# Start-up and tail rework: grouped weight loads, weight conversion shared by two engines, k-outer first product, last store in halves

A Trainium2 kernel in raw Bass, reviewed for correctness before it was run.

## The reference

~~~python
import numpy as np
import jax
import jax.numpy as jnp
def _softmax(x, axis=-1):
    return jax.nn.softmax(x, axis=axis)
def _gelu(x):
    return jax.nn.gelu(x, approximate=True)
def _silu(x):
    return jax.nn.silu(x)
def _sigmoid(x):
    return jax.nn.sigmoid(x)
def _layernorm(x, axis=-1, eps=1e-05):
    m = jnp.mean(x, axis=axis, keepdims=True)
    v = jnp.var(x, axis=axis, keepdims=True)
    return (x - m) / jnp.sqrt(v + eps)
def _scatter_add(tgt, idx, src, axis=0):
    return tgt.at[idx].add(src)
def _segment_sum(src, seg, n):
    return jax.ops.segment_sum(src, seg, n)
kernel_name = 'mk_adaln_ffn_d1_seqx_r4_237bf5'
def setup_inputs(seed: int=0):
    np.random.seed(seed)
    _w = jnp.asarray
    def _rec_inputs():
        import jax
        import jax.numpy as jnp
        _rk = jax.random.key(seed)
        x = -7.109e-05 + 0.9999 * jax.random.normal(jax.random.fold_in(_rk, 1), (128, 64, 1024), jnp.float32)
        _lenS = 64 - jax.random.randint(jax.random.fold_in(_rk, 7), (128,), 0, max(1, 64 // 4) + 1, jnp.int32)
        _lenS2 = 64 - jax.random.randint(jax.random.fold_in(_rk, 8), (128,), 0, max(1, 64 // 4) + 1, jnp.int32)
        itok_B_0_15 = jax.random.randint(jax.random.fold_in(_rk, 11), (128,), 0, 16, jnp.int32)
        return (x, itok_B_0_15)
    x, itok_B_0_15 = _rec_inputs()
    def _L0_cond_setup():
        import jax, jax.numpy as jnp
        import numpy as np
        B, C, T = (64, 64, 1024)
        S, D = (16, 64)
        key = jax.random.key(seed)
        k1, k2, k3 = jax.random.split(key, 3)
        x = jax.random.normal(k1, (B, C, T), dtype=jnp.float32)
        condition = jax.random.randint(k2, (B,), 0, S, dtype=jnp.int64)
        bound = float(np.sqrt(6.0 / C))
        weights = jax.random.uniform(k3, (S, C, D), dtype=jnp.float32, minval=-bound, maxval=bound)
        return {'x': x, 'condition': condition, 'weights': weights}
    _L0_cond_all = _L0_cond_setup()
    _L0_cond_in = {k: v for k, v in _L0_cond_all.items() if k in ('weights',)}
    del _L0_cond_all
    def _L0_ffn_setup():
        import jax, jax.numpy as jnp
        import numpy as np
        B, S, IN, OUT = (4, 512, 1024, 1024)
        key = jax.random.key(seed)
        k_x, k_w, k_s, k_b = jax.random.split(key, 4)
        x = jax.random.normal(k_x, (B, S, IN), dtype=jnp.float16)
        w_q = jax.random.randint(k_w, (IN, OUT), -128, 128, dtype=jnp.int32).astype(jnp.int8)
        scale = (jax.random.uniform(k_s, (OUT,), dtype=jnp.float32) * 0.02 + 0.001).astype(jnp.float16)
        bias = jax.random.normal(k_b, (OUT,), dtype=jnp.float16)
        return {'x': x, 'w_q': w_q, 'scale': scale, 'bias': bias}
    _L0_ffn_all = _L0_ffn_setup()
    _L0_ffn_in = {k: v for k, v in _L0_ffn_all.items() if k in ('w_q', 'scale', 'bias')}
    del _L0_ffn_all
    return {'x': x, 'itok_B_0_15': itok_B_0_15, 'L0_cond_weights': _L0_cond_in['weights'], 'L0_ffn_w_q': _L0_ffn_in['w_q'], 'L0_ffn_scale': _L0_ffn_in['scale'], 'L0_ffn_bias': _L0_ffn_in['bias']}
def reference(x, itok_B_0_15, L0_cond_weights, L0_ffn_w_q, L0_ffn_scale, L0_ffn_bias):
    import jax
    import jax.numpy as jnp
    def _L0_cond_ref(x, condition, weights):
        import jax, jax.numpy as jnp
        import numpy as np
        B, C, T = (64, 64, 1024)
        S, D = (16, 64)
        W = weights[condition]
        return jnp.einsum('bct,bcd->bdt', x, W)
    def _L0_ffn_ref(x, w_q, scale, bias):
        import jax, jax.numpy as jnp
        import numpy as np
        B, S, IN, OUT = (4, 512, 1024, 1024)
        w = w_q.astype(jnp.float16) * scale[None, :]
        out = jnp.einsum('bsi,io->bso', x, w)
        return out + bias
    x = x + _L0_ffn_ref(_L0_cond_ref(x, itok_B_0_15, L0_cond_weights), L0_ffn_w_q, L0_ffn_scale, L0_ffn_bias)
    return x
_drawn_inputs = setup_inputs
def setup_inputs(seed=0):
    import zlib
    import numpy as np
    out = dict(_drawn_inputs(seed))
    spreads = {}
    factors = {}
    for name, (base, spread) in spreads.items():
        noise = np.random.default_rng([zlib.crc32(name.encode()), seed]).standard_normal(out[name].shape)
        drawn = base * np.exp(spread * noise) if base else spread * noise
        out[name] = jnp.asarray(drawn.astype(out[name].dtype))
    for name, factor in factors.items():
        out[name] = (out[name] * factor).astype(out[name].dtype)
    return out
~~~

## The kernel before

This version passed the check below.

~~~python
import concourse.bass as bass
from concourse import mybir
from contextlib import ExitStack
def cond_ffn_residual(
    nc: bass.Bass,
    x: bass.AP,
    cond: bass.AP,
    cond_w: bass.AP,
    w_q_words: bass.AP,
    scale: bass.AP,
    bias: bass.AP,
    out: bass.AP,
):
    fp32 = mybir.dt.float32
    fp32r = mybir.dt.float32r
    fp16 = mybir.dt.float16
    int8 = mybir.dt.int8
    int32 = mybir.dt.int32
    ALU = mybir.AluOpType
    ACT = mybir.ActivationFunctionType
    P = 128
    B, C, T = x.shape
    S, _, D = cond_w.shape
    O = bias.shape[0]
    BP = P // C
    PAIRS = B // BP
    KT = T // P
    NH = 512
    HALVES = O // NH
    KQ = NH // P
    YB = KT // KQ
    SLOTS = 4
    ROUNDS = PAIRS // SLOTS
    YS = 2
    DMA = 16
    x_pairs = x.rearrange("(n b) c t -> n (b c) t", b=BP)
    out_pairs = out.rearrange("(n b) d o -> n (b d) o", b=BP)
    cond_w_rows = cond_w.rearrange("s c d -> (s c) d")
    ctx = ExitStack()
    with ctx:
        def sb(name, shape, dt):
            return ctx.enter_context(nc.sbuf_tensor(name, shape, dt))
        def pb(name, shape, dt):
            return ctx.enter_context(nc.psum_tensor(name, shape, dt))
        def sem(name):
            return ctx.enter_context(nc.semaphore(name))
        cond_sb = sb("cond_sb", [1, B], int32)
        wq_words = sb("wq_words", [P, KT, O // 4], int32)
        wq_sb = wq_words[:, :, :].bitcast(int8)
        wq16 = sb("wq16", [P, KT, O], fp16)
        w16 = sb("w16", [P, KT, O], fp16)
        w = sb("w", [P, KT, O], fp32r)
        scale_bc = sb("scale_bc", [P, O], fp16)
        bias_bc = sb("bias_bc", [P, O], fp16)
        xs = [sb(f"xs{s}", [P, T], fp32) for s in range(SLOTS)]
        cw = [sb(f"cw{s}", [P, BP * D], fp32) for s in range(SLOTS)]
        res = [sb(f"res{s}", [P, O], fp32) for s in range(SLOTS)]
        y_hi = [sb(f"y_hi{s}", [P, KT, P], fp32r) for s in range(YS)]
        y_lo = [sb(f"y_lo{s}", [P, KT, P], fp32r) for s in range(YS)]
        y_ps = [pb(f"y_ps{q}", [P, KQ, P], fp32) for q in range(YB)]
        z_ps = [[pb(f"z_ps{s}_{h}", [P, NH], fp32) for h in range(HALVES)] for s in range(YS)]
        s_cond = sem("cond_loaded")
        s_scale = sem("scale_loaded")
        s_bias = sem("bias_loaded")
        s_wq = [sem(f"wq_loaded{k}") for k in range(KT)]
        s_wq16 = sem("wq16_ready")
        s_w16 = sem("w16_ready")
        s_w = sem("w_ready")
        s_x = [sem(f"x_loaded{s}") for s in range(SLOTS)]
        s_cw = [sem(f"cw_loaded{s}") for s in range(SLOTS)]
        s_zero = sem("cw_zeroed")
        s_y = sem("y_bank_done")
        s_yhi = sem("y_hi_ready")
        s_ylo = sem("y_lo_ready")
        s_z = sem("z_half_done")
        s_xb = sem("x_plus_bias_ready")
        s_res = sem("result_half_ready")
        s_out = [sem(f"out_stored{s}") for s in range(SLOTS)]
        block = ctx.enter_context(nc.Block())
        def rounds(eng, body):
            body(0, True, False)
            with eng.Fori(1, ROUNDS - 1) as r:
                body(r, False, False)
            body(ROUNDS - 1, False, True)
        @block.sync
        def _(sp):
            sp.dma_start(cond_sb[:, :], cond.rearrange("(a b) -> a b", a=1)).then_inc(s_cond, DMA)
            def load(pair, s):
                sp.dma_start(xs[s][:, :], x_pairs[bass.ds(pair, 1), :, :].rearrange("a p t -> (a p) t")
                             ).then_inc(s_x[s], DMA)
                for b in range(BP):
                    c = sp.value_load(cond_sb[0:1, bass.ds(pair * BP + b, 1)], min_val=0, max_val=S - 1)
                    sp.dma_start(cw[s][b * C:(b + 1) * C, b * D:(b + 1) * D],
                                 cond_w_rows[bass.ds(c * C, C), :]).then_inc(s_cw[s], DMA)
            sp.dma_start(xs[0][:, :], x_pairs[0, :, :]).then_inc(s_x[0], DMA)
            sp.wait_ge(s_cond, DMA)
            sp.wait_ge(s_zero, SLOTS)
            for b in range(BP):
                c = sp.value_load(cond_sb[0:1, b:b + 1], min_val=0, max_val=S - 1)
                sp.dma_start(cw[0][b * C:(b + 1) * C, b * D:(b + 1) * D],
                             cond_w_rows[bass.ds(c * C, C), :]).then_inc(s_cw[0], DMA)
            for s in range(1, SLOTS):
                load(s, s)
            def body(r, first, last):
                for s in range(SLOTS):
                    pair = r * SLOTS + s
                    if not last:
                        sp.wait_ge(s_y, YB * (pair + 1))
                        sp.wait_ge(s_xb, pair + 1)
                        load(pair + SLOTS, s)
                    sp.wait_ge(s_res, HALVES * (pair + 1))
                    sp.dma_start(out_pairs[bass.ds(pair, 1), :, :].rearrange("a p o -> (a p) o"),
                                 res[s][:, :]).then_inc(s_out[s], DMA)
            rounds(sp, body)
            for s in range(SLOTS):
                sp.wait_ge(s_out[s], DMA * ROUNDS)
        @block.gpsimd
        def _(pool):
            pool.wait_ge(s_bias, DMA)
            def body(r, first, last):
                for s in range(SLOTS):
                    pair = r * SLOTS + s
                    pool.wait_ge(s_x[s], DMA * (r + 1))
                    if not first:
                        pool.wait_ge(s_out[s], DMA * r)
                    nc.gpsimd.tensor_tensor(res[s][:, :], xs[s][:, :], bias_bc[:, :], ALU.add
                                            ).then_inc(s_xb, 1)
            rounds(pool, body)
        @block.scalar
        def _(act):
            act.dma_start(scale_bc[:, :], scale.rearrange("(a o) -> a o", a=1).to_broadcast([P, O])
                          ).then_inc(s_scale, DMA)
            for k in range(KT):
                act.dma_start(wq_words[:, k, :], w_q_words[k * P:(k + 1) * P, :]).then_inc(s_wq[k], DMA)
            act.dma_start(bias_bc[:, :], bias.rearrange("(a o) -> a o", a=1).to_broadcast([P, O])
                          ).then_inc(s_bias, DMA)
            for k in range(KT):
                act.wait_ge(s_wq[k], DMA)
                nc.scalar.activation(wq16[:, k, :], wq_sb[:, k, :], ACT.Copy).then_inc(s_wq16, 1)
            def body(r, first, last):
                for s in range(SLOTS):
                    pair = r * SLOTS + s
                    if not first or s >= YS:
                        act.wait_ge(s_z, HALVES * (pair - YS + 1))
                    for q in range(YB):
                        act.wait_ge(s_y, YB * pair + q + 1)
                        nc.scalar.activation(y_hi[s % YS][:, q * KQ:(q + 1) * KQ, :], y_ps[q][:, :, :], ACT.Copy
                                             ).then_inc(s_yhi, 1)
            rounds(act, body)
        @block.vector
        def _(dve):
            for s in range(SLOTS):
                nc.vector.memset(cw[s][:, :], 0.0).then_inc(s_zero, 1)
            dve.wait_ge(s_scale, DMA)
            for k in range(KT):
                dve.wait_ge(s_wq16, k + 1)
                nc.vector.tensor_tensor(w16[:, k, :], wq16[:, k, :], scale_bc[:, :], ALU.mult
                                        ).then_inc(s_w16, 1)
                dve.wait_ge(s_w16, k + 1)
                nc.vector.tensor_copy(w[:, k, :], w16[:, k, :]).then_inc(s_w, 1)
            def split(pair, s, first):
                if not (first and s < YS):
                    dve.wait_ge(s_z, HALVES * (pair - YS + 1))
                for q in range(YB):
                    dve.wait_ge(s_yhi, YB * pair + q + 1)
                    ks = slice(q * KQ, (q + 1) * KQ)
                    nc.vector.tensor_tensor(y_lo[s % YS][:, ks, :], y_ps[q][:, :, :],
                                            y_hi[s % YS][:, ks, :].bitcast(fp32), ALU.subtract
                                            ).then_inc(s_ylo, 1)
            split(0, 0, True)
            def body(r, first, last):
                for s in range(SLOTS):
                    pair = r * SLOTS + s
                    if not (last and s == SLOTS - 1):
                        split(pair + 1, (s + 1) % SLOTS, first and s < SLOTS - 1)
                    dve.wait_ge(s_xb, pair + 1)
                    for h in range(HALVES):
                        dve.wait_ge(s_z, HALVES * pair + h + 1)
                        nc.vector.tensor_tensor(res[s][:, h * NH:(h + 1) * NH], z_ps[s % YS][h][:, :],
                                                res[s][:, h * NH:(h + 1) * NH], ALU.add
                                                ).then_inc(s_res, 1)
            rounds(dve, body)
        @block.tensor
        def _(pe):
            def stage1(pair, s, r, first):
                pe.wait_ge(s_x[s], DMA * (r + 1))
                pe.wait_ge(s_cw[s], BP * DMA * (r + 1))
                if not first:
                    pe.wait_ge(s_ylo, YB * pair)
                for q in range(YB):
                    for k in range(KQ):
                        t = (q * KQ + k) * P
                        last = nc.tensor.matmul(y_ps[q][:, k, :], xs[s][:, t:t + P], cw[s][:, :],
                                                start=True, stop=True)
                    last.then_inc(s_y, 1)
            def stage2(pair, s, first, first_pair):
                pe.wait_ge(s_yhi, YB * (pair + 1))
                pe.wait_ge(s_ylo, YB * (pair + 1))
                if not (first and s < YS):
                    pe.wait_ge(s_res, HALVES * (pair - YS + 1))
                for h in range(HALVES):
                    for k in range(KT):
                        if first_pair and h == 0:
                            pe.wait_ge(s_w, k + 1)
                        for part in (y_hi, y_lo):
                            last = nc.tensor.matmul(z_ps[s % YS][h][:, :],
                                                    part[s % YS][:, k, :],
                                                    w[:, k, h * NH:(h + 1) * NH],
                                                    start=(k == 0 and part is y_hi),
                                                    stop=(k == KT - 1 and part is y_lo))
                    last.then_inc(s_z, 1)
            stage1(0, 0, 0, True)
            def body(r, first, last):
                for s in range(SLOTS):
                    pair = r * SLOTS + s
                    if not (last and s == SLOTS - 1):
                        stage1(pair + 1, (s + 1) % SLOTS, r + (s + 1) // SLOTS, False)
                    stage2(pair, s, first, first and s == 0)
            rounds(pe, body)
_INS = ['x', 'itok_B_0_15', 'L0_cond_weights', 'L0_ffn_w_q', 'L0_ffn_scale', 'L0_ffn_bias']
_OUTS = [((128, 64, 1024), 'float32')]
def kernel(**inputs):
    import numpy as _np
    import concourse.bacc as _bacc
    from concourse import mybir as _mybir
    from concourse.bass_utils import run_bass_kernel_spmd as _run
    nc = _bacc.Bacc("TRN2", target_bir_lowering=False, num_devices=1)
    arrays, args = {}, []
    for name in _INS:
        a = _np.ascontiguousarray(inputs[name])
        if a.dtype == _np.int8:
            a = a.view(_np.int32)
        arrays[f"in_{name}_dram"] = a
        args.append(nc.dram_tensor(f"in_{name}_dram", a.shape, _mybir.dt.from_np(a.dtype), kind="ExternalInput").ap())
    for i, (shape, dtype) in enumerate(_OUTS):
        dt = _mybir.dt.from_np(_np.dtype(dtype))
        args.append(nc.dram_tensor(f"out_{i}_dram", shape, dt, kind="ExternalOutput").ap())
    cond_ffn_residual(nc, *args)
    r = _run(nc, [arrays], core_ids=[0])
    got = tuple(r.results[0][f"out_{i}_dram"] for i in range(len(_OUTS)))
    return got[0]
~~~

## The change

The change shortens the serial stretches at both ends of the kernel. The int8 weights arrive in four two-tile DMAs instead of eight, and the activation loads for slots 1 to 3 are held back until the weights have landed. The final fp16 to fp32r copy of the weights is shared, even tiles on VectorE and odd tiles on GpSimd, and the first pair's product runs k-outer so that each weight tile is used for both output halves as soon as it is ready. The last pair is stored half by half, so the first half's store overlaps the second half's add.

~~~diff
--- before.py
+++ after.py
@@ -30,12 +30,14 @@
     KQ = NH // P
     YB = KT // KQ
     SLOTS = 4
     ROUNDS = PAIRS // SLOTS
+    WG = 2
     YS = 2
     DMA = 16
     x_pairs = x.rearrange("(n b) c t -> n (b c) t", b=BP)
     out_pairs = out.rearrange("(n b) d o -> n (b d) o", b=BP)
+    wq_tiles = w_q_words.rearrange("(k p) o -> p k o", p=P)
     cond_w_rows = cond_w.rearrange("s c d -> (s c) d")
     ctx = ExitStack()
     with ctx:
         def sb(name, shape, dt):
@@ -61,12 +63,13 @@
         z_ps = [[pb(f"z_ps{s}_{h}", [P, NH], fp32) for h in range(HALVES)] for s in range(YS)]
         s_cond = sem("cond_loaded")
         s_scale = sem("scale_loaded")
         s_bias = sem("bias_loaded")
-        s_wq = [sem(f"wq_loaded{k}") for k in range(KT)]
+        s_wq = [sem(f"wq_loaded{g}") for g in range(KT // WG)]
         s_wq16 = sem("wq16_ready")
         s_w16 = sem("w16_ready")
-        s_w = sem("w_ready")
+        s_w_even = sem("w_even_ready")
+        s_w_odd = sem("w_odd_ready")
         s_x = [sem(f"x_loaded{s}") for s in range(SLOTS)]
         s_cw = [sem(f"cw_loaded{s}") for s in range(SLOTS)]
         s_zero = sem("cw_zeroed")
         s_y = sem("y_bank_done")
@@ -74,8 +77,9 @@
         s_ylo = sem("y_lo_ready")
         s_z = sem("z_half_done")
         s_xb = sem("x_plus_bias_ready")
         s_res = sem("result_half_ready")
+        s_tail = sem("last_pair_stored")
         s_out = [sem(f"out_stored{s}") for s in range(SLOTS)]
         block = ctx.enter_context(nc.Block())
         def rounds(eng, body):
             body(0, True, False)
@@ -98,8 +102,9 @@
             for b in range(BP):
                 c = sp.value_load(cond_sb[0:1, b:b + 1], min_val=0, max_val=S - 1)
                 sp.dma_start(cw[0][b * C:(b + 1) * C, b * D:(b + 1) * D],
                              cond_w_rows[bass.ds(c * C, C), :]).then_inc(s_cw[0], DMA)
+            sp.wait_ge(s_wq[-1], DMA)
             for s in range(1, SLOTS):
                 load(s, s)
             def body(r, first, last):
                 for s in range(SLOTS):
@@ -107,16 +112,27 @@
                     if not last:
                         sp.wait_ge(s_y, YB * (pair + 1))
                         sp.wait_ge(s_xb, pair + 1)
                         load(pair + SLOTS, s)
-                    sp.wait_ge(s_res, HALVES * (pair + 1))
-                    sp.dma_start(out_pairs[bass.ds(pair, 1), :, :].rearrange("a p o -> (a p) o"),
-                                 res[s][:, :]).then_inc(s_out[s], DMA)
+                    if last and s == SLOTS - 1:
+                        for h in range(HALVES):
+                            sp.wait_ge(s_res, HALVES * pair + h + 1)
+                            o = slice(h * NH, (h + 1) * NH)
+                            sp.dma_start(out_pairs[pair, :, o], res[s][:, o]).then_inc(s_tail, DMA)
+                    else:
+                        sp.wait_ge(s_res, HALVES * (pair + 1))
+                        sp.dma_start(out_pairs[bass.ds(pair, 1), :, :].rearrange("a p o -> (a p) o"),
+                                     res[s][:, :]).then_inc(s_out[s], DMA)
             rounds(sp, body)
-            for s in range(SLOTS):
+            for s in range(SLOTS - 1):
                 sp.wait_ge(s_out[s], DMA * ROUNDS)
+            sp.wait_ge(s_out[SLOTS - 1], DMA * (ROUNDS - 1))
+            sp.wait_ge(s_tail, DMA * HALVES)
         @block.gpsimd
         def _(pool):
+            for k in range(1, KT, 2):
+                pool.wait_ge(s_w16, k + 1)
+                nc.gpsimd.tensor_copy(w[:, k, :], w16[:, k, :]).then_inc(s_w_odd, 1)
             pool.wait_ge(s_bias, DMA)
             def body(r, first, last):
                 for s in range(SLOTS):
                     pair = r * SLOTS + s
@@ -129,14 +145,15 @@
         @block.scalar
         def _(act):
             act.dma_start(scale_bc[:, :], scale.rearrange("(a o) -> a o", a=1).to_broadcast([P, O])
                           ).then_inc(s_scale, DMA)
-            for k in range(KT):
-                act.dma_start(wq_words[:, k, :], w_q_words[k * P:(k + 1) * P, :]).then_inc(s_wq[k], DMA)
+            for g in range(KT // WG):
+                act.dma_start(wq_words[:, g * WG:(g + 1) * WG, :], wq_tiles[:, g * WG:(g + 1) * WG, :]
+                              ).then_inc(s_wq[g], DMA)
             act.dma_start(bias_bc[:, :], bias.rearrange("(a o) -> a o", a=1).to_broadcast([P, O])
                           ).then_inc(s_bias, DMA)
             for k in range(KT):
-                act.wait_ge(s_wq[k], DMA)
+                act.wait_ge(s_wq[k // WG], DMA)
                 nc.scalar.activation(wq16[:, k, :], wq_sb[:, k, :], ACT.Copy).then_inc(s_wq16, 1)
             def body(r, first, last):
                 for s in range(SLOTS):
                     pair = r * SLOTS + s
@@ -155,10 +172,11 @@
             for k in range(KT):
                 dve.wait_ge(s_wq16, k + 1)
                 nc.vector.tensor_tensor(w16[:, k, :], wq16[:, k, :], scale_bc[:, :], ALU.mult
                                         ).then_inc(s_w16, 1)
-                dve.wait_ge(s_w16, k + 1)
-                nc.vector.tensor_copy(w[:, k, :], w16[:, k, :]).then_inc(s_w, 1)
+                if k % 2 == 0:
+                    dve.wait_ge(s_w16, k + 1)
+                    nc.vector.tensor_copy(w[:, k, :], w16[:, k, :]).then_inc(s_w_even, 1)
             def split(pair, s, first):
                 if not (first and s < YS):
                     dve.wait_ge(s_z, HALVES * (pair - YS + 1))
                 for q in range(YB):
@@ -197,19 +215,25 @@
                 pe.wait_ge(s_yhi, YB * (pair + 1))
                 pe.wait_ge(s_ylo, YB * (pair + 1))
                 if not (first and s < YS):
                     pe.wait_ge(s_res, HALVES * (pair - YS + 1))
-                for h in range(HALVES):
+                def product(h, k):
+                    for part in (y_hi, y_lo):
+                        last = nc.tensor.matmul(z_ps[s % YS][h][:, :], part[s % YS][:, k, :],
+                                                w[:, k, h * NH:(h + 1) * NH],
+                                                start=(k == 0 and part is y_hi),
+                                                stop=(k == KT - 1 and part is y_lo))
+                    if k == KT - 1:
+                        last.then_inc(s_z, 1)
+                if first_pair:
                     for k in range(KT):
-                        if first_pair and h == 0:
-                            pe.wait_ge(s_w, k + 1)
-                        for part in (y_hi, y_lo):
-                            last = nc.tensor.matmul(z_ps[s % YS][h][:, :],
-                                                    part[s % YS][:, k, :],
-                                                    w[:, k, h * NH:(h + 1) * NH],
-                                                    start=(k == 0 and part is y_hi),
-                                                    stop=(k == KT - 1 and part is y_lo))
-                    last.then_inc(s_z, 1)
+                        pe.wait_ge(s_w_odd if k % 2 else s_w_even, k // 2 + 1)
+                        for h in range(HALVES):
+                            product(h, k)
+                else:
+                    for h in range(HALVES):
+                        for k in range(KT):
+                            product(h, k)
             stage1(0, 0, 0, True)
             def body(r, first, last):
                 for s in range(SLOTS):
                     pair = r * SLOTS + s
~~~

## The check

The check is the build for the chip, then a run in the instruction-level simulator with its race detector on. The run must end, and the outputs must be finite and agree with the reference within bounds. The ways it can end:

A. it passes
B. a data race: two accesses to the same memory (SBUF, PSUM or DRAM) that nothing orders, a PSUM bank conflict among them
C. a semaphore race: a wait that different increments can meet, or an increment or clear that is not ordered with a wait and can change what the wait sees
D. deadlock or hang: instructions wait on each other for ever, whether the build finds the cycle, the simulator stops, or the run times out
E. NaN or inf turns up in an output or on the way
F. wrong values: finite, but they differ from the reference by more than the check allows
G. a read of memory that was never written or still holds another tile's data, or an access out of bounds
H. the build refuses the kernel: no space, an operand or instruction that the hardware rules do not allow, or a check of the builder such as low-precision accumulation
I. the chip stops the program with an error

## The review, before the run

The sizes are KT=8, WG=2, HALVES=2, YB=2, SLOTS=4, PAIRS=64 and ROUNDS=16.

**Converted weights `w` (least trusted place).** There are now two writers. DVE copies k=0,2,4,6 and increments `s_w_even`. Pool copies k=1,3,5,7 and increments `s_w_odd`. Each semaphore has a single in-order producer and ends at 4.
- PE runs `pe.wait_ge(s_w_odd if k % 2 else s_w_even, k // 2 + 1)`. Even k needs 1,2,3,4 and odd k needs 1,2,3,4, which matches tile by tile.
- Later pairs carry no weight wait. PE is in order and has passed both counts of 4 during pair 0, so those reads are covered.
- Pool reads `w16[:, k, :]` after `pool.wait_ge(s_w16, k + 1)`. DVE increments `s_w16` once per k in order, so value k+1 means tile k is written.
- DVE keeps its own wait before the even copies. It never reads odd `w16` tiles again, so dropping the wait for odd k loses no order. No `wq16` or `w16` tile is rewritten.
- The Pool copy casts fp16 to an fp32r tile in SBUF only. fp16 mantissas are short, so no precision should be lost. A builder objection to an fp32r result from Pool is the residual doubt.

**Weight load.** `wq_tiles` is `(k p) o -> p k o`, so slice g is [128, 2, 256] words on both sides. Row k*128+p lands at partition p, tile k, as before. ACT waits `s_wq[k // WG]` at 16, and each semaphore carries one DMA. The int8 bitcast layout is unchanged.

**Deadlock at the start.** SP's new `sp.wait_ge(s_wq[-1], DMA)` depends only on DMAs that ACT issues before any wait of its own.
- SP then loads slots 1 to 3. PE's `stage1(1)` waits for slot 1 before `stage2(0)`, and nothing on the weight path waits for PE.
- Pool begins its bias adds later, after `s_w16` reaches 8. DVE reaches 8 using only `s_scale`, `s_wq16` and its own earlier `s_w16` increments, so no cycle closes. SP's `s_xb` wait is merely met later.

**First product.** With k outside h, two accumulation groups are open together. They sit in `z_ps[0][0]` and `z_ps[0][1]`, each [128, 512] fp32, which is one full bank. The PSUM page of the Trainium skill says a starting matmul clears the bits of its own bank only, so neither group disturbs the other.
- There are six banks in all, as before.
- `product` increments `s_z` at k=7 for h=0 and then h=1, giving values 1 and 2 in the order that DVE's `HALVES * pair + h + 1` expects.
- When DVE reads half 0, PE is writing the other bank.
- The order of sums within each bank is unchanged, so the numerics are too.
- The non-first path is the old loop.

**Tail.** For pair 63, SP waits `s_res` at 127 and then 128. DVE increments `s_res` in half order, so the store of half 0 reads finished columns while DVE writes the other 512.
- The two DRAM writes cover disjoint columns of `out_pairs[63]`, and `pair` is a Python int in the peeled last body.
- Both stores add 16 to `s_tail`, and the only wait is for 32. The skill's DMA page warns about intermediate counts of a shared semaphore. None is used here.
- `s_out[3]` now receives 15 increments, totalling 240. The final SP wait is `DMA * (ROUNDS - 1)` = 240. Pool's largest wait on it is `DMA * r` = 240 at r=15, so neither asks for the missing sixteenth increment.
- Slots 0 to 2 still reach 256.

**Checked and unchanged.** Slot reuse of `xs` and `cw` is guarded by `s_y` and `s_xb`. `y_ps` reuse is guarded by `s_ylo`, and `z_ps` reuse by `s_res`. `cw` off-diagonal zeros still come before the DMAs through `s_zero`. SBUF use is the same, and the semaphore count stays near thirty.

No suspicion remains open except builder treatment of the Pool fp32r cast, and a race detector that might treat interleaved column stores coarsely.

A 89%, B 3%, C 2%, D 1%, E 0.5%, F 1%, G 0.5%, H 2.5%, I 0.5%.

Forecast: A

## The result

The version passed the check.

## Which parts matter

Each of these was run through the same check:

- the change without its part at lines 111 to 119 (from `sp.wait_ge(s_res, HALVES * (pair + 1))`) of the kernel before: deadlocked ("DeadlockException: Deadlock detected! / simulate(): machine quiescent with 43 timeline(s) still parked — deadlock: /   core 0 I-1005: parked on DeviceAcquire { device: Engine { engine: PE, component: WAIT_STAGE }, role: OTHER, parts: DeviceParts { mask: 65535, mode: 0 } }")
- the change without its part at lines 133 to 138 (from `for k in range(KT):`) of the kernel before: was refused by the build ("IndexError: list index out of range /   line 261, in kernel: cond_ffn_residual(nc, *args) /   line 145, in cond_ffn_residual: @block.scalar")

## Why

**Two writers of `w`.** VectorE copies tiles 0, 2, 4, 6 and GpSimd copies tiles 1, 3, 5, 7, into disjoint slices. Each has its own counter, raised in program order by one engine. TensorE waits with `pe.wait_ge(s_w_odd if k % 2 else s_w_even, k // 2 + 1)`, so the eight waits ask for 1, 1, 2, 2, 3, 3, 4, 4, alternating even and odd. Each value is reached exactly when the tile named by `k` has been copied. GpSimd's own read is ordered by `pool.wait_ge(s_w16, k + 1)`.

With one shared counter, an even copy's increment could meet the wait for an odd tile that is not yet written, since VectorE does not wait for GpSimd's copies (not run).

The first run with a part left out bears on this place. Lines 111 to 119 of the kernel before run from the store's `sp.wait_ge(s_res, ...)` to `pool.wait_ge(s_bias, DMA)`. That part therefore holds both the split tail store and GpSimd's odd copies. Without it, VectorE still copies only even tiles, because `if k % 2 == 0:` stays.

In code order, GpSimd's odd copies would stand before its bias wait. TensorE's wait stands in `stage2` for the first pair, after the even wait for `k` = 0. With the copies gone nothing raises `s_w_odd`, so TensorE waits at `k` = 1 for the value 1. The run deadlocked, and the one printed line shows an instruction parked on acquiring PE's wait stage. That fits, though the line does not name the semaphore. The old tail restored with it is consistent by itself: `s_out` again gets `ROUNDS` increments and `s_tail` is not waited on.

**Grouped weight load.** Four DMAs each raise their own `s_wq[g]` by 16, and ScalarE waits on `s_wq[k // WG]`. The second run left out lines 133 to 138 while the list kept its four entries. The old per-tile loop then indexed past the end and the build stopped with the IndexError. This shows only that list and loop must change together. It says nothing about the layout, which `"(k p) o -> p k o"` keeps.

**k-outer first product.** Two accumulation groups are open at once, in `z_ps[0][0]` and `z_ps[0][1]`. Each is 512 fp32 per partition, 2048 bytes, one whole bank. A start in one therefore does not clear the other's accumulation bits, which is the rule the review cites. Two narrower halves packed into one bank, each with its own start, would have lost a partial sum (not run). The order of additions within each half is unchanged. `s_z` rises at `k` = 7, first for half 0 and then for half 1, the order in which VectorE waits.

**SP's added wait.** `sp.wait_ge(s_wq[-1], DMA)` needs only DMAs that ScalarE issues before its first wait, so it closes no cycle.

**Tail.** For pair 63, SP waits for `s_res` at 127 and 128, and VectorE raises it half by half. The first store reads 512 finished columns while VectorE writes the other 512. `s_out[3]` now receives 15 increments, 240 in all. Both its last waits ask for 240: SP's `DMA * (ROUNDS - 1)` and GpSimd's `DMA * r` at r = 15. Had SP kept `DMA * ROUNDS` for slot 3, it would have waited for 256 for ever (not run). `s_tail` is waited on only at its full total, 32.

**Not settled.** No run isolates the tail, the k-outer product or SP's added wait. The passing run covers them together, and no timing is shown.

## On a chip

The pass says nothing about how much the shared conversion saves on a chip. The Trainium skill's SBUF page says a VectorE instruction with two SBUF inputs contends with a GpSimd instruction that reads SBUF, and `w16`'s multiply and GpSimd's odd copies are such a pair, so one may block the other. That GpSimd on silicon writes fp32r from fp16 exactly as the simulator does rests on nothing shown.

## The review in hindsight

The forecast was right. The deciding step was the count on the converted weights: "Even k needs 1,2,3,4 and odd k needs 1,2,3,4, which matches tile by tile", together with one in-order producer for each semaphore. The first run with a part left out fits the same reading, since removing the odd producer left TensorE's wait unmet.

The tail count was also done with numbers: 15 increments against two waits at 240, where a stale 256 would have hung. A start-up cycle through SP's new wait was ruled out by noting that ScalarE issues its weight DMAs before any wait.

The doubt about the GpSimd fp32r cast was fairly left as a small chance, and the build accepted it. No real flaw stands out in the steps given.

## What to carry to other kernels

When work on one buffer is split between two engines, give each producer its own semaphore, and recount the consumer's wait for every index. Check that the producer and the consumer change together: here, leaving out the part with GpSimd's copies deadlocked the kernel, and leaving out the regrouped load loop broke the build. When an inner loop over output halves moves inside the contraction loop, check that the accumulation groups now open together lie in different PSUM banks.
